# Rebalancing the expert stage, the lane-boundary setup and the gated combine of the tail across ScalarE and VectorE

A Trainium2 kernel in raw Bass, reviewed for correctness before it was run.

## The reference

~~~python
import numpy as np
import jax
import jax.numpy as jnp
def _softmax(x, axis=-1):
    return jax.nn.softmax(x, axis=axis)
def _gelu(x):
    return jax.nn.gelu(x, approximate=True)
def _silu(x):
    return jax.nn.silu(x)
def _sigmoid(x):
    return jax.nn.sigmoid(x)
def _layernorm(x, axis=-1, eps=1e-05):
    m = jnp.mean(x, axis=axis, keepdims=True)
    v = jnp.var(x, axis=axis, keepdims=True)
    return (x - m) / jnp.sqrt(v + eps)
def _scatter_add(tgt, idx, src, axis=0):
    return tgt.at[idx].add(src)
def _segment_sum(src, seg, n):
    return jax.ops.segment_sum(src, seg, n)
kernel_name = 'mk_lm_tower_d1_tok_ids256_r4_7fa771'
def setup_inputs(seed: int=0):
    np.random.seed(seed)
    _w = jnp.asarray
    def _rec_inputs():
        import jax
        import jax.numpy as jnp
        _rk = jax.random.key(seed)
        x = jax.random.randint(jax.random.fold_in(_rk, 1), (64, 256), 0, 4360, jnp.int32)
        return x
    x = _rec_inputs()
    def _L0_tok_setup():
        import jax, jax.numpy as jnp
        import numpy as np
        VOCAB = 4360
        PROJ = 64
        PAD_IDX = 0
        key = jax.random.key(seed)
        k1, k2 = jax.random.split(key)
        x = jax.random.randint(k1, (64, 512), 0, VOCAB, dtype=jnp.int64)
        W = jax.random.normal(k2, (PROJ, VOCAB), dtype=jnp.float32) * 0.02
        return {'x': x, 'W': W}
    _L0_tok_all = _L0_tok_setup()
    _L0_tok_in = {k: v for k, v in _L0_tok_all.items() if k in ('W',)}
    del _L0_tok_all
    def _L0_attn_setup():
        import jax, jax.numpy as jnp
        import numpy as np
        key = jax.random.key(seed)
        k1, k2 = jax.random.split(key)
        B, N, D = (4, 1024, 64)
        inp = jax.random.normal(k1, (B, N, D), dtype=jnp.float32)
        q_weight = jax.random.normal(k2, (D, D), dtype=jnp.float32)
        return {'input': inp, 'q_weight': q_weight}
    _L0_attn_all = _L0_attn_setup()
    _L0_attn_in = {k: v for k, v in _L0_attn_all.items() if k in ('q_weight',)}
    del _L0_attn_all
    def _L0_ffn_setup():
        import jax, jax.numpy as jnp
        import numpy as np
        B, N, D = (16, 1024, 64)
        NUM_EXPERTS, TOP_K, HEADS = (4, 2, 4)
        N_EDGES = 262144
        LN_EPS = 1e-05
        def _layernorm(x, g, b):
            mu = x.mean(-1, keepdims=True)
            var = ((x - mu) ** 2).mean(-1, keepdims=True)
            return (x - mu) * jax.lax.rsqrt(var + LN_EPS) * g + b
        def _forward(x, edge_index, W_gat, att_src, att_dst, b_gat, ln_gamma, ln_beta, W1, b1, W2, b2):
            Bc, Nc, Dc = x.shape
            M = Bc * Nc
            x_flat = x.reshape(M, Dc)
            h = (x_flat @ W_gat).reshape(M, HEADS, NUM_EXPERTS)
            loops = jnp.arange(M, dtype=edge_index.dtype)
            src = jnp.concatenate([edge_index[0], loops])
            dst = jnp.concatenate([edge_index[1], loops])
            a_src = (h * att_src).sum(-1)
            a_dst = (h * att_dst).sum(-1)
            e = jax.nn.leaky_relu(a_src[src] + a_dst[dst], negative_slope=0.2)
            e_max = jax.ops.segment_max(e, dst, num_segments=M)
            ee = jnp.exp(e - e_max[dst])
            denom = jax.ops.segment_sum(ee, dst, num_segments=M)
            alpha = ee / (denom[dst] + 1e-16)
            msg = h[src] * alpha[:, :, None]
            agg = jax.ops.segment_sum(msg, dst, num_segments=M).reshape(M, HEADS * NUM_EXPERTS) + b_gat
            scores = _layernorm(agg, ln_gamma, ln_beta).reshape(M, HEADS, NUM_EXPERTS).mean(1)
            scores = scores.reshape(Bc, Nc, NUM_EXPERTS)
            topk_s, topk_i = jax.lax.top_k(scores, TOP_K)
            w = jax.nn.softmax(topk_s, axis=-1)
            out = jnp.zeros_like(x)
            for ei in range(NUM_EXPERTS):
                g = jnp.where(topk_i == ei, w, 0.0).sum(-1)
                hh = jax.nn.gelu(x @ W1[ei] + b1[ei], approximate=False)
                out = out + g[..., None] * (hh @ W2[ei] + b2[ei])
            return out
        key = jax.random.key(seed)
        ks = jax.random.split(key, 8)
        s = 0.05
        return {'x': jax.random.normal(ks[0], (B, N, D), jnp.float32), 'W_gat': jax.random.normal(ks[1], (D, HEADS * NUM_EXPERTS), jnp.float32) * s, 'att_src': jax.random.normal(ks[2], (HEADS, NUM_EXPERTS), jnp.float32) * s, 'att_dst': jax.random.normal(ks[3], (HEADS, NUM_EXPERTS), jnp.float32) * s, 'b_gat': jnp.zeros((HEADS * NUM_EXPERTS,), jnp.float32), 'ln_gamma': jnp.ones((HEADS * NUM_EXPERTS,), jnp.float32), 'ln_beta': jnp.zeros((HEADS * NUM_EXPERTS,), jnp.float32), 'W1': jax.random.normal(ks[4], (NUM_EXPERTS, D, 2 * D), jnp.float32) * s, 'b1': jnp.zeros((NUM_EXPERTS, 2 * D), jnp.float32), 'W2': jax.random.normal(ks[5], (NUM_EXPERTS, 2 * D, D), jnp.float32) * s, 'b2': jnp.zeros((NUM_EXPERTS, D), jnp.float32), 'edge_index': jax.random.randint(ks[6], (2, N_EDGES), 0, B * N, jnp.int32)}
    _L0_ffn_all = _L0_ffn_setup()
    _L0_ffn_in = {k: v for k, v in _L0_ffn_all.items() if k in ('W_gat', 'att_src', 'att_dst', 'b_gat', 'ln_gamma', 'ln_beta', 'W1', 'b1', 'W2', 'b2', 'edge_index')}
    del _L0_ffn_all
    return {'x': x, 'L0_tok_W': _L0_tok_in['W'], 'L0_attn_q_weight': _L0_attn_in['q_weight'], 'L0_ffn_W_gat': _L0_ffn_in['W_gat'], 'L0_ffn_att_src': _L0_ffn_in['att_src'], 'L0_ffn_att_dst': _L0_ffn_in['att_dst'], 'L0_ffn_b_gat': _L0_ffn_in['b_gat'], 'L0_ffn_ln_gamma': _L0_ffn_in['ln_gamma'], 'L0_ffn_ln_beta': _L0_ffn_in['ln_beta'], 'L0_ffn_W1': _L0_ffn_in['W1'], 'L0_ffn_b1': _L0_ffn_in['b1'], 'L0_ffn_W2': _L0_ffn_in['W2'], 'L0_ffn_b2': _L0_ffn_in['b2'], 'L0_ffn_edge_index': _L0_ffn_in['edge_index']}
def reference(x, L0_tok_W, L0_attn_q_weight, L0_ffn_W_gat, L0_ffn_att_src, L0_ffn_att_dst, L0_ffn_b_gat, L0_ffn_ln_gamma, L0_ffn_ln_beta, L0_ffn_W1, L0_ffn_b1, L0_ffn_W2, L0_ffn_b2, L0_ffn_edge_index):
    import jax
    import jax.numpy as jnp
    def _L0_tok_ref(x, W):
        import jax, jax.numpy as jnp
        import numpy as np
        VOCAB = 4360
        PROJ = 64
        PAD_IDX = 0
        out = jnp.take(W.T, x, axis=0)
        mask = (x != PAD_IDX)[..., None]
        return jnp.where(mask, out, jnp.zeros((), dtype=out.dtype))
    def _L0_attn_ref(input, q_weight):
        import jax, jax.numpy as jnp
        import numpy as np
        query = jnp.einsum('bnd,de->bne', input, q_weight)
        att = jax.nn.sigmoid(jnp.einsum('bnd,bmd->bnm', query, input))
        value = jnp.einsum('bnm,bmd->bnd', att, input)
        return value
    def _L0_ffn_ref(x, W_gat, att_src, att_dst, b_gat, ln_gamma, ln_beta, W1, b1, W2, b2, edge_index):
        import jax, jax.numpy as jnp
        import numpy as np
        B, N, D = (16, 1024, 64)
        NUM_EXPERTS, TOP_K, HEADS = (4, 2, 4)
        N_EDGES = 262144
        LN_EPS = 1e-05
        def _layernorm(x, g, b):
            mu = x.mean(-1, keepdims=True)
            var = ((x - mu) ** 2).mean(-1, keepdims=True)
            return (x - mu) * jax.lax.rsqrt(var + LN_EPS) * g + b
        def _forward(x, edge_index, W_gat, att_src, att_dst, b_gat, ln_gamma, ln_beta, W1, b1, W2, b2):
            Bc, Nc, Dc = x.shape
            M = Bc * Nc
            x_flat = x.reshape(M, Dc)
            h = (x_flat @ W_gat).reshape(M, HEADS, NUM_EXPERTS)
            loops = jnp.arange(M, dtype=edge_index.dtype)
            src = jnp.concatenate([edge_index[0], loops])
            dst = jnp.concatenate([edge_index[1], loops])
            a_src = (h * att_src).sum(-1)
            a_dst = (h * att_dst).sum(-1)
            e = jax.nn.leaky_relu(a_src[src] + a_dst[dst], negative_slope=0.2)
            e_max = jax.ops.segment_max(e, dst, num_segments=M)
            ee = jnp.exp(e - e_max[dst])
            denom = jax.ops.segment_sum(ee, dst, num_segments=M)
            alpha = ee / (denom[dst] + 1e-16)
            msg = h[src] * alpha[:, :, None]
            agg = jax.ops.segment_sum(msg, dst, num_segments=M).reshape(M, HEADS * NUM_EXPERTS) + b_gat
            scores = _layernorm(agg, ln_gamma, ln_beta).reshape(M, HEADS, NUM_EXPERTS).mean(1)
            scores = scores.reshape(Bc, Nc, NUM_EXPERTS)
            topk_s, topk_i = jax.lax.top_k(scores, TOP_K)
            w = jax.nn.softmax(topk_s, axis=-1)
            out = jnp.zeros_like(x)
            for ei in range(NUM_EXPERTS):
                g = jnp.where(topk_i == ei, w, 0.0).sum(-1)
                hh = jax.nn.gelu(x @ W1[ei] + b1[ei], approximate=False)
                out = out + g[..., None] * (hh @ W2[ei] + b2[ei])
            return out
        return _forward(x, edge_index, W_gat, att_src, att_dst, b_gat, ln_gamma, ln_beta, W1, b1, W2, b2)
    h = _L0_tok_ref(x, L0_tok_W)
    h = h + _L0_attn_ref(_layernorm(h, axis=-1), L0_attn_q_weight)
    h = h + _L0_ffn_ref(_layernorm(h, axis=-1), L0_ffn_W_gat, L0_ffn_att_src, L0_ffn_att_dst, L0_ffn_b_gat, L0_ffn_ln_gamma, L0_ffn_ln_beta, L0_ffn_W1, L0_ffn_b1, L0_ffn_W2, L0_ffn_b2, L0_ffn_edge_index)
    return h
_drawn_inputs = setup_inputs
def setup_inputs(seed=0):
    import zlib
    import numpy as np
    out = dict(_drawn_inputs(seed))
    spreads = {'L0_ffn_b_gat': (0.0, 0.8),
     'L0_ffn_ln_gamma': (1.0, 0.6),
     'L0_ffn_ln_beta': (0.0, 0.8),
     'L0_ffn_b1': (0.0, 0.8),
     'L0_ffn_b2': (0.0, 0.8)}
    factors = {'L0_ffn_W_gat': 8.0,
     'L0_ffn_att_src': 8.0,
     'L0_ffn_att_dst': 8.0,
     'L0_ffn_W1': 8.0,
     'L0_ffn_W2': 8.0}
    for name, (base, spread) in spreads.items():
        noise = np.random.default_rng([zlib.crc32(name.encode()), seed]).standard_normal(out[name].shape)
        drawn = base * np.exp(spread * noise) if base else spread * noise
        out[name] = jnp.asarray(drawn.astype(out[name].dtype))
    for name, factor in factors.items():
        out[name] = (out[name] * factor).astype(out[name].dtype)
    return out
~~~

## The kernel before

This version passed the check below.

Parts that the change does not touch are left out, as marked.

~~~python
from contextlib import ExitStack
import concourse.bass as bass
from concourse import mybir
import numpy as np
ALU = mybir.AluOpType
ACT = mybir.ActivationFunctionType
AX = mybir.AxisListType
F32 = mybir.dt.float32
BF16 = mybir.dt.bfloat16
I32 = mybir.dt.int32
U32 = mybir.dt.uint32
P = 128
BIG = 1.0e38
LN_EPS = 1e-5
DEN_EPS = 1e-16
SLOPE = 0.2
TAB_W = 32
SUM_W = 20
ROW_W = 24
def build(nc, tok, emb, qw, wgat, att_src, att_dst, b_gat, gamma, beta, w1, b1, w2, b2, esrc, edst, out):
    NB = tok.shape[1]
    NTOK = P * NB
    D = emb.shape[1]
    HE = wgat.shape[1]
    EX, HID = w1.shape[1], w1.shape[2]
    HD = HE // EX
    EB = esrc.shape[1]
    NSLOT = P * (EB + NB)
    LANE = NSLOT // P
    FLAG = NTOK
    BATCHES = NB // 2
    GRP = 4
    STEPS = EB // BATCHES // GRP
    HALF = STEPS // 2 * GRP
    HPAIR, CODED = 8, 3
    CH = LANE // P
    assert (D, HE, EX, HID) == (64, 16, 4, 128) and NB == P and STEPS == 8
    assert CH == HALF + 1 and CH * P == LANE and HD * (EX + 1) == SUM_W
    srt = nc.dram_tensor("sorted_sources", [NSLOT, 1], I32, kind="Internal").ap()
    table = nc.dram_tensor("node_table", [NTOK, TAB_W], F32, kind="Internal").ap()
    rows = nc.dram_tensor("slot_rows", [NSLOT + P, ROW_W], F32, kind="Internal").ap()
    yexp = nc.dram_tensor("expert_rows", [P, NB, EX * D], F32, kind="Internal").ap()
    with ExitStack() as ctx:
        def sb(name, shape, dt=F32):
            return ctx.enter_context(nc.sbuf_tensor(name, shape, dt))
        def ps(name, shape, dt=F32):
            return ctx.enter_context(nc.psum_tensor(name, shape, dt))
        def sem(name):
            return ctx.enter_context(nc.semaphore(name))
# ... lines 50 to 72 left out
        X = sb("X", [P, NB + 2, D])
# ... lines 74 to 165 left out
        TB = 16
# ... lines 167 to 260 left out
        lane_carryT = sem("lane_carryT")
        mend_idx = sem("mend_idx")
        mend_expo = sem("mend_expo")
        mend_exp = sem("mend_exp")
        mend_ready = sem("mend_ready")
        mend_in = sem("mend_in")
        mend_out = sem("mend_out")
        tidx_ready = sem("tidx_ready")
        tail_rows = [sem(f"tail_rows{s}") for s in range(2)]
        dve_tail = sem("dve_tail")
        y_loaded = [sem(f"y_loaded{s}") for s in range(2)]
        tail_var = sem("tail_var")
        tail_std = sem("tail_std")
        tail_sub = sem("tail_sub")
        tail_exp = sem("tail_exp")
        out_ready = sem("out_ready")
        out_stored = [sem(f"out_stored{s}") for s in range(2)]
        block = ctx.enter_context(nc.Block())
        TAIL = 29
        PREP2 = 8
        class Chain:
            def __init__(self, eng, s, base=0):
                self.eng, self.s, self.base, self.n, self.at = eng, s, base, 0, 0
            def turn(self, i, per_turn):
                self.at, self.per, self.n = i * per_turn, per_turn, 0
            def mark(self, ins):
                ins.then_inc(self.s, 1)
                self.n += 1
                return self.at + (self.base + self.n)
            def step(self, ins):
                self.eng.wait_ge(self.s, self.mark(ins))
            def end_turn(self, turns):
                assert self.n == self.per, (self.n, self.per)
                self.at, self.base, self.n = 0, self.base + turns * self.per, 0
        def lone_wait(eng, s, value):
            eng.wait_ge(s, value)
# ... lines 297 to 300 left out
        def _(sp):
            sp.dma_start(dst, edst).then_inc(edges_in, 16)
            sp.dma_start(ids[:, 0:NB], tok).then_inc(loaded, 16)
            sp.dma_start(w1_s[:, :, :], w1).then_inc(table_stored, 16)
            sp.dma_start(w2_s[:, :, :], w2).then_inc(orow_stored[0], 16)
            sp.dma_start(b1_s[:, :], b1).then_inc(orow_stored[1], 16)
            sp.dma_start(b2_s[:, :], b2).then_inc(y_stored, 16)
            for t, a in ((att_s[:, 0, :], att_src), (att_s[:, 1, :], att_dst), (gate_p[:, 0, :], b_gat),
                         (gate_p[:, 1, :], gamma), (gate_p[:, 2, :], beta)):
                sp.dma_start(t, a.broadcast_to([P, HE])).then_inc(loaded, 16)
            sp.wait_ge(consts2, 3)
            sp.dma_start(rows[NSLOT:NSLOT + P, :], ones_f[:, 0:ROW_W]).then_inc(spare_rows, 16)
            sp.wait_ge(blank_ready, 1)
            sp.dma_start(srt[:, :].rearrange("(p t) o -> p (t o)", p=P), srt_s[:, 0:LANE]).then_inc(list_blank, 16)
            tab_v = table.rearrange("(k p) f -> p k f", p=P)
            with sp.Fori(0, BATCHES) as i:
                sp.wait_ge(table_ready, i + 1)
                sp.dma_start(tab_v[:, bass.ds(i * 2, 2), :], tabt[:, :, :]).then_inc(table_stored, 16)
            for s in range(2):
                sp.wait_ge(scattered[s], 16 + BATCHES * HALF * 16)
            sp.dma_start(srt_s[:, 0:LANE], srt[:, :].rearrange("(p t) o -> p (t o)", p=P)).then_inc(sorted_in, 16)
            rows_v = rows[0:NSLOT, :].rearrange("(p t) f -> p t f", p=P)
            with sp.Fori(0, BATCHES) as i:
                for s in range(2):
                    sp.wait_ge(orow_ready, i * 2 + (s + 2))
                    sp.dma_start(rows_v[:, bass.ds(i * (2 * CH) + s * CH, CH), :],
                                 orow[:, s, :, :]).then_inc(orow_stored[s], 16)
                sp.wait_ge(y_ready, i + 2)
                sp.dma_start(yexp[:, bass.ds(i * 2, 2), :], y_out[:, :, :]).then_inc(y_stored, 16)
            sp.wait_ge(y_stored, 16 + BATCHES * 16)
            with sp.Fori(0, NB // TB // 2) as i:
                for s in range(2):
                    sp.wait_ge(tidx_ready, i * 2 + (s + 1))
                    sp.dma_start(y_ring[:, s, :, :],
                                 yexp[:, bass.ds(i * (2 * TB) + s * TB, TB), :]).then_inc(y_loaded[s], 16)
        @block.gpsimd
        def _(pool):
            pool.iota(iota2[:, :, :], [[1, P], [0, 2]], base=0, channel_multiplier=0,
                      allow_small_or_imprecise_dtypes=True).then_inc(consts, 1)
            for s in range(2):
                pool.dma_start(src[:, s * (EB // 2):(s + 1) * (EB // 2)], esrc[:, s * (EB // 2):(s + 1) * (EB // 2)]
                               ).then_inc(scattered[s], 16)
            pool.memset(ident_b[:, :], 0.0).then_inc(consts2, 1)
# ... lines 344 to 346 left out
            pool.wait_ge(consts2, 3)
            pool.affine_select(out=ident_b[:, :], in_=ident_b[:, :], compare_op=ALU.not_equal, fill=1.0, base=0,
                               pattern=[[-1, P]], channel_multiplier=1).then_inc(consts, 1)
            pool.affine_select(out=ident_f[:, :], in_=ident_f[:, :], compare_op=ALU.not_equal, fill=1.0, base=0,
# ... lines 351 to 353 left out
            pool.iota(flat_id[:, :], [[1, P]], base=0, channel_multiplier=P,
                      allow_small_or_imprecise_dtypes=True).then_inc(consts, 1)
            pool.memset(srt_s[:, :], FLAG).then_inc(blank_ready, 1)
            pool.memset(diff, 0.0).then_inc(diff_made, 1)
            for n, (base, half) in enumerate(((0, 0.5), (1, -0.5), (1 - P, 0.5))):
# ... lines 359 to 380 left out
            with pool.Fori(0, BATCHES) as i:
                for s in range(2):
                    lone_wait(pool, sidx_ready, i * 2 + (s + 2))
                    for c in range(HALF):
                        pool.indirect_dma_start(srt, bass.IndirectOffsetOnAxis(ap=sidx[:, s, c:c + 1], axis=0),
                                                spay[:, s, c:c + 1], None).then_inc(scattered[s], 16)
            pool.wait_ge(first_ready, 1)
            pool.wait_ge(table_stored, 16 + BATCHES * 16)
            pool.indirect_dma_start(first_row[:, :], None, table,
                                    bass.IndirectOffsetOnAxis(ap=first_u[:, 0:1], axis=0)).then_inc(first_in, 16)
            with pool.Fori(0, BATCHES) as i:
                for s in range(2):
# ... lines 393 to 399 left out
            pool.wait_ge(spare_rows, 16)
            pool.wait_ge(mend_idx, 1)
            pool.indirect_dma_start(mrow[:, :], None, rows,
                                    bass.IndirectOffsetOnAxis(ap=mendu[:, 0:1], axis=0)).then_inc(mend_in, 16)
            pool.wait_ge(mend_ready, 1)
            pool.indirect_dma_start(rows, bass.IndirectOffsetOnAxis(ap=mendu[:, 1:2], axis=0),
                                    mout[:, :], None).then_inc(mend_out, 16)
            pool.wait_ge(mend_out, 16)
            with pool.Fori(0, NB // TB // 2) as i:
                for s in range(2):
                    lone_wait(pool, tidx_ready, i * 2 + (s + 1))
                    for c in range(TB):
                        pool.indirect_dma_start(trow[:, s, c, :], None, rows,
# ... lines 413 to 415 left out
        def _(pe):
# ... lines 417 to 509 left out
            pe.matmul(ps_y[:, 0, 0:P], zero_b[:, :], zero_b[:, :], start=True, stop=True,
                      skip_group_check=True).then_inc(y_mm, 1)
            with pe.Fori(0, BATCHES) as i:
                pe.wait_ge(hid_ready, i * EX + 1)
                for e in range(EX):
                    pe.matmul(ps_hid[e], w1_s[:, e, :], xn2T[:, bass.ds(i * (2 * P), 2 * P)],
                              start=True, stop=True).then_inc(hid_mm, 1)
                pe.wait_ge(y_ready, i + 1)
                for a in range(2):
                    for e in range(EX):
                        if a == 0:
                            pe.wait_ge(hid_ready, i * EX + (e + 2))
                        pe.matmul(ps_y[:, a, e * D:(e + 1) * D], hid[:, e, a * P:(a + 1) * P], w2_s[:, e, :],
                                  start=True, stop=False)
                        last = pe.matmul(ps_y[:, a, e * D:(e + 1) * D], ones_f[0:1, :], b2_s[0:1, e * D:(e + 1) * D],
                                         start=False, stop=True)
                last.then_inc(y_mm, 1)
            pe.wait_ge(lane_ends, 1)
            for n in range(3):
# ... lines 529 to 534 left out
        def _(act):
# ... lines 536 to 541 left out
            for s in range(2):
                act.activation(eidx[:, s, :], ids[:, 2 * s:2 * s + 2], ACT.Copy).then_inc(eidx_ready, 1)
            act.wait_ge(prep, 4)
            act.activation(minus_hi, digit_i, ACT.Copy, bias=0.5, scale=-1.0).then_inc(code_steps, 1)
            act.wait_ge(code_steps, 1)
            act.wait_ge(iota_ready, 1)
            with act.Fori(0, NB // 4) as i:
                for s in range(2):
                    act.wait_ge(emb_rows[s], i * 32 + 32)
                    for a in range(2):
                        k = i * 4 + (2 * s + a)
                        act.activation(X[:, bass.ds(k, 1), :].rearrange("p o d -> p (o d)"), erow[:, s, a, :],
                                       ACT.Copy, scale=keep[:, bass.ds(k, 1)]).then_inc(emb_kept, 1)
                    act.activation(eidx[:, s, :], ids[:, bass.ds(i * 4 + (4 + 2 * s), 2)], ACT.Copy
                                   ).then_inc(eidx_ready, 1)
# ... lines 557 to 563 left out
            act.wait_ge(hist_done, EB // 16 + 2)
            act.activation(code_sum[:, 1, :], ps_code[1], ACT.Copy).then_inc(code_ready, 1)
            def copy_hiT(grp, s):
                act.wait_ge(hiT_mm, grp + 1)
                act.activation(hiT_b[:, :, :], ps_hiT[:, s, :, :], ACT.Copy)
                act.activation(hiT[:, s, :, :], ps_hiT[:, s, :, :], ACT.Copy).then_inc(hiT_ready, 1)
            def std_of(i, n):
                act.wait_ge(var_ready, i * 2 + (n + 1))
                act.activation(std[:, n, :], vare[:, n, :], ACT.Sqrt).then_inc(std_ready, 1)
            def attend(i, t):
                if t == 7:
                    act.wait_ge(normT_mm, i * 2 + 1)
                    act.activation(xnT[:, :], ps_tr[0:D, 0:2 * P], ACT.Copy).then_inc(normT_ready, 1)
                if t == 11:
                    act.wait_ge(q_mm, i + 1)
                    act.activation(qT[:, :], ps_tr[0:D, 256:512], ACT.Copy).then_inc(q_ready, 1)
                if t == 15:
                    act.wait_ge(score_mm, i + 1)
# ... lines 582 to 584 left out
                if t == 27:
                    act.wait_ge(normT_mm, i * 2 + 2)
                    act.activation(xnT2[:, :], ps_tr[0:D, 0:2 * P], ACT.Copy).then_inc(normT_ready, 1)
                if t == 29:
                    act.wait_ge(normT_ready, i * 2 + 2)
# ... lines 590 to 592 left out
            with act.Fori(0, BATCHES) as i:
                std_of(i, 0)
                for g in range(STEPS):
                    s = g % 2
                    for b in range(GRP):
# ... lines 598 to 600 left out
                        act.wait_ge(counted, i * (STEPS * GRP) + (GRP * g + b + 1))
                        act.activation(count[:, b, :], ps_cnt[b % 2], ACT.Copy).then_inc(count_ready, 1)
                        attend(i, GRP * g + b)
            act.wait_ge(slot_mm, EB + 1)
            act.activation(hid[:, 0, 0:EX], b1_s[:, :], ACT.Copy).then_inc(hid_ready, 1)
            act.activation(y_out[:, 0, 0:EX], b1_s[:, :], ACT.Copy).then_inc(y_ready, 1)
            act.activation(orow[:, 0, 0, 0:EX], b1_s[:, :], ACT.Copy).then_inc(orow_ready, 1)
            with act.Fori(0, BATCHES) as i:
                for s in range(2):
                    act.wait_ge(expo_ready, i * 2 + (s + 1))
                    act.activation(ex[:, s, :, :], expo[:, s, :, :], ACT.Exp).then_inc(exp_ready, 1)
                    act.wait_ge(run_ready, i * 2 + (s + 1))
                    act.wait_ge(orow_stored[s], i * 16 + 16)
                    act.activation(orow[:, s, :, 0:SUM_W].rearrange("p t f -> p f t"),
                                   run[:, s, :, 1:CH + 1], ACT.Copy)
                    act.activation(orow[:, s, :, SUM_W:ROW_W].rearrange("p t f -> p f t"),
                                   mx[:, s, :, 1:CH + 1], ACT.Copy).then_inc(orow_ready, 1)
                act.wait_ge(y_mm, i + 1)
                for e in range(EX):
                    act.wait_ge(hid_mm, i * EX + (e + 1))
                    act.activation(hid[:, e, :], ps_hid[e], ACT.Gelu, bias=b1_s[:, e:e + 1]).then_inc(hid_ready, 1)
                act.wait_ge(y_mm, i + 2)
                act.wait_ge(y_stored, i * 16 + 16)
                act.activation(y_out[:, :, :], ps_y, ACT.Copy).then_inc(y_ready, 1)
            act.wait_ge(lane_expo, 1)
            act.activation(lexp[:, :, :], lexp[:, :, :], ACT.Exp).then_inc(lane_exp, 1)
            act.wait_ge(mend_expo, 1)
            act.activation(mexp[:, :, :], mexp[:, :, :], ACT.Exp).then_inc(mend_exp, 1)
            out_v = out.rearrange("(k p) d -> p k d", p=P)
            with act.Fori(0, NB // TB // 2) as i:
                for s in range(2):
                    act.wait_ge(tail_var, i * 2 + (s + 1))
                    act.activation(red[:, 3, :], red[:, 2, :], ACT.Sqrt).then_inc(tail_std, 1)
                    act.wait_ge(tail_sub, i * 2 + (s + 1))
                    act.activation(gate[:, :, :], sc4[:, :, :], ACT.Exp).then_inc(tail_exp, 1)
                    act.wait_ge(out_ready, i * 2 + (s + 1))
                    act.dma_start(out_v[:, bass.ds(i * (2 * TB) + s * TB, TB), :], o_ring[:, s, :, :]
                                  ).then_inc(out_stored[s], 16)
            for s in range(2):
                act.wait_ge(out_stored[s], 16 + NB // TB // 2 * 16)
        @block.vector
        def _(dve):
            V = nc.vector
            c = Chain(dve, prep)
            c.mark(V.memset(ids[:, NB:NB + 4], 0))
            dve.wait_ge(loaded, 16 * 6)
            c.mark(V.tensor_scalar(keep[:, 0:NB], ids[:, 0:NB], 0, None, ALU.not_equal))
            c.mark(V.memset(digit[:, EB // 2:EB // 2 + 4, :, :], 0.0))
            dve.wait_ge(edges_in, 16)
            c.step(V.tensor_scalar(digit_i, dst, 7, None, ALU.logical_shift_right))
            c.step(V.tensor_copy(digit[:, 0:EB // 2, 0, :], digit_i.rearrange("p (a b) -> p a b", b=2)))
            c.step(V.tensor_scalar(low_i, dst, P - 1, None, ALU.bitwise_and))
            c.step(V.tensor_copy(digit[:, 0:EB // 2, 1, :], low_i.rearrange("p (a b) -> p a b", b=2)))
            dve.wait_ge(consts, 6)
# ... lines 655 to 661 left out
            with dve.Fori(0, EB // 64) as i:
                for j in range(4):
# ... lines 664 to 668 left out
                    V.tensor_tensor(hot16[:, j % 2, own:HPAIR, 1], iota2[:, :, :].unsqueeze(1).broadcast_to(full),
                                    low.unsqueeze(2).broadcast_to(full), ALU.is_equal).then_inc(hot_ready, 1)
            dve.wait_ge(hist_done, EB // 16 + 2)
            V.tensor_copy(code_sum[:, 0, :], ps_code[0]).then_inc(hot_ready, 1)
# ... lines 673 to 704 left out
            def layer_norm_stats(chain, n):
# ... lines 706 to 708 left out
                chain.step(V.bn_aggr(mv[:, n, 1, :], stats[:, n, 1, :]))
                V.tensor_scalar(vare[:, n, :], mv[:, n, :, 1], LN_EPS, None, ALU.add).then_inc(var_ready, 1)
            def layer_norm(i, n, to):
                dve.wait_ge(std_ready, i * 2 + (n + 1))
# ... lines 713 to 717 left out
            def attend(i, t):
# ... lines 719 to 728 left out
                if t == 29:
# ... lines 730 to 734 left out
                    for n in range(2):
                        a.mark(V.tensor_tensor(hatt[:, n, :, :], hv,
                                               att_s[:, n, :].unsqueeze(1).broadcast_to([P, 2, HE]), ALU.mult))
                    dve.wait_ge(dve_att, a.at + (a.base + a.n))
                    for n in range(2):
                        m = V.tensor_reduce(tabt[:, :, SUM_W + n * HD:SUM_W + (n + 1) * HD],
# ... lines 741 to 783 left out
            c2.step(V.tensor_scalar(node[:, 1, CH:CH + 1], ps_tr[:, 0:1], -1.0, None, ALU.add))
            V.tensor_scalar(first_u[:, :], node[:, 1, CH:CH + 1], 0.0, None, ALU.max).then_inc(first_ready, 1)
            for s in range(2):
                c2.mark(V.memset(keep4[:, s, :, 0:1], 0.0))
# ... lines 788 to 793 left out
            c2.step(V.tensor_copy(ad[:, 1, :, CH], first_row[:, SUM_W + HD:SUM_W + 2 * HD]))
            def stream_index(chain, s, at):
                sv = srt_s[:, bass.ds(at, CH)]
                chain.mark(V.tensor_copy(start[:, s, 0:1], node[:, 1 - s, CH:CH + 1]))
                chain.step(V.tensor_scalar(start[:, s, 1:CH + 1], sv, FLAG, None, ALU.is_ge))
                chain.step(V.tensor_tensor_scan(node[:, s, :], ones_f[:, 0:CH + 1], start[:, s, :], 0.0,
                                                ALU.mult, ALU.add))
                chain.step(V.scalar_tensor_tensor(self_id[:, s, :], node[:, s, 1:CH + 1], -float(FLAG),
                                                  start[:, s, 1:CH + 1], ALU.add, ALU.mult))
                V.tensor_tensor(gidx[:, s, :], self_id[:, s, :], sv, ALU.add).then_inc(gidx_ready, 1)
            dve.wait_ge(sorted_in, 16)
            stream_index(c2, 0, 0)
            stream_index(c2, 1, CH)
            st = Chain(dve, dve_str)
            with dve.Fori(0, BATCHES) as i:
                st.turn(i, 36)
                for s in range(2):
                    r = 1 - s
                    at = i * (2 * CH) + s * CH
                    sv = srt_s[:, bass.ds(at, CH)].unsqueeze(1).broadcast_to([P, HD, CH])
                    dve.wait_ge(orow_ready, i * 2 + (s + 1))
                    st.mark(V.tensor_scalar(keep4[:, s, :, 1:CH + 1], sv, FLAG, None, ALU.is_lt))
                    st.mark(V.tensor_scalar(neg4[:, s, :, 1:CH + 1], sv, FLAG, -BIG, ALU.is_ge, ALU.mult))
                    st.mark(V.tensor_copy(ad_in[:, s, :, 0], ad[:, r, :, CH]))
                    st.mark(V.tensor_copy(e_in[:, s, :, 0], mx[:, r, :, CH]))
                    st.mark(V.tensor_copy(add[:, s, :, 0], run[:, r, :, CH]))
                    dve.wait_ge(gathered[s], i * (CH * 16) + CH * 16)
                    g_t = grow[:, s, :, :].rearrange("p t f -> p f t")
                    st.step(V.scalar_tensor_tensor(ad_in[:, s, :, 1:CH + 1], sv, FLAG,
                                                   g_t[:, SUM_W + HD:SUM_W + 2 * HD, :], ALU.is_ge, ALU.mult))
                    flat = lambda t: t[:, s, :, :].rearrange("p f t -> p (f t)")
# ... lines 825 to 832 left out
                    st.step(V.tensor_tensor(expo[:, s, 0:HD, :], mx[:, s, :, 0:CH], mx[:, s, :, 1:CH + 1],
                                            ALU.subtract))
                    V.tensor_scalar(expo[:, s, 0:HD, :], expo[:, s, 0:HD, :], 0.0, None, ALU.min
                                    ).then_inc(expo_ready, 1)
                    dve.wait_ge(exp_ready, i * 2 + (s + 1))
                    fan = [P, HD, EX + 1, CH]
                    st.mark(V.tensor_tensor(decay[:, s, :, 1:CH + 1].rearrange("p (h e) t -> p h e t", h=HD),
                                            ex[:, s, 0:HD, :].unsqueeze(2).broadcast_to(fan),
                                            keep4[:, s, :, 1:CH + 1].unsqueeze(2).broadcast_to(fan), ALU.mult))
                    st.step(V.tensor_tensor(add[:, s, :, 1:CH + 1].rearrange("p (h e) t -> p h e t", h=HD),
                                            g_t[:, 0:SUM_W, :].rearrange("p (h e) t -> p h e t", h=HD),
                                            ex[:, s, HD:2 * HD, :].unsqueeze(2).broadcast_to(fan), ALU.mult))
                    stream_index(st, s, at + 2 * CH)
                    V.tensor_tensor_scan(flat(run), flat(decay), flat(add), 0.0, ALU.mult, ALU.add
                                         ).then_inc(run_ready, 1)
                    dve.wait_ge(run_ready, i * 2 + (s + 1))
                st.end_turn(BATCHES)
            m_ = Chain(dve, dve_mend)
            m_.step(V.tensor_scalar(key, srt_s[:, 0:LANE], float(FLAG), float(LANE), ALU.is_lt, ALU.mult))
            m_.step(V.tensor_tensor(key, key, col_no[:, :], ALU.add))
            m_.step(V.tensor_reduce(fstart[:, :], key, AX.X, ALU.min))
            V.tensor_scalar(lane_sum[:, 2, :], fstart[:, 0:1].broadcast_to([P, SUM_W]), float(LANE), None, ALU.is_lt)
            V.tensor_copy(lane_sum[:, 1, :].rearrange("p (h e) -> p h e", h=HD),
                          mx[:, 1, :, CH:CH + 1].broadcast_to([P, HD, EX + 1]))
            V.tensor_copy(lane_sum[:, 0, :], run[:, 1, :, CH]).then_inc(lane_ends, 1)
            m_.step(V.tensor_tensor(mendq[:, 0:1], slot_base[:, :], fstart[:, :], ALU.add))
            m_.mark(V.tensor_tensor(mendq[:, 1:2], trash[:, :], mendq[:, 0:1], ALU.subtract))
            m_.step(V.tensor_scalar(mendq[:, 2:3], fstart[:, :], 0.0, None, ALU.is_equal))
            m_.mark(V.scalar_tensor_tensor(mendq[:, 3:4], mendq[:, 1:2], mendq[:, 2:3], mendq[:, 0:1],
                                           ALU.mult, ALU.add))
            m_.mark(V.tensor_scalar(mendu[:, 0:1], mendq[:, 0:1], 0.0, None, ALU.max))
            dve.wait_ge(dve_mend, m_.n)
            V.tensor_copy(mendu[:, 1:2], mendq[:, 3:4]).then_inc(mend_idx, 1)
            m_.mark(V.memset(lmax[:, 0:1], -BIG))
            m_.mark(V.memset(lsum[:, 0:1], 0.0))
            dve.wait_ge(lane_endsT, 1)
            m_.step(V.tensor_copy(laneT[:, :, :], ps_tr[0:SUM_W, 0:3 * P].rearrange("p (n l) -> p n l", n=3)))
            m_.step(V.tensor_scalar(lneg[:, :], laneT[:, 2, :], -BIG, None, ALU.mult))
            m_.step(V.tensor_tensor_scan(lmax[:, 1:P + 1], lneg[:, :], laneT[:, 1, :], -BIG, ALU.add, ALU.max))
            m_.mark(V.tensor_tensor(lexp[:, 1, :], laneT[:, 1, :], lmax[:, 1:P + 1], ALU.subtract))
            m_.step(V.tensor_tensor(lexp[:, 0, :], lmax[:, 0:P], lmax[:, 1:P + 1], ALU.subtract))
            V.tensor_scalar(lexp[:, 0, :], lexp[:, 0, :], 0.0, None, ALU.min).then_inc(lane_expo, 1)
            m_.step(V.tensor_scalar(lneg[:, :], laneT[:, 2, :], -1.0, 1.0, ALU.mult, ALU.add))
            dve.wait_ge(lane_exp, 1)
            m_.mark(V.tensor_tensor(lexp[:, 0, :], lexp[:, 0, :], lneg[:, :], ALU.mult))
            m_.step(V.tensor_tensor(lexp[:, 1, :], lexp[:, 1, :], laneT[:, 0, :], ALU.mult))
            V.tensor_tensor_scan(lsum[:, 1:P + 1], lexp[:, 0, :], lexp[:, 1, :], 0.0, ALU.mult, ALU.add
                                 ).then_inc(lane_carry, 1)
            dve.wait_ge(lane_carryT, 1)
            m_.step(V.tensor_copy(carry[:, :, :],
                                  ps_sc[:, 0, 0:64].rearrange("p (n f) -> p n f", n=2)[:, :, 0:SUM_W]))
            dve.wait_ge(mend_in, 16)
# ... lines 885 to 887 left out
            V.tensor_tensor(mexp[:, 0, :], cmax, mmax[:, :], ALU.subtract)
            V.tensor_tensor(mexp[:, 1, :], mrow[:, SUM_W:ROW_W], mmax[:, :], ALU.subtract).then_inc(mend_expo, 1)
            dve.wait_ge(mend_exp, 1)
            for n, part in ((0, carry[:, 0, :]), (1, mrow[:, 0:SUM_W])):
                m_.mark(V.tensor_tensor(mtmp[:, n, :].rearrange("p (h e) -> p h e", h=HD),
                                        part.rearrange("p (h e) -> p h e", h=HD),
                                        mexp[:, n, :].unsqueeze(2).broadcast_to([P, HD, EX + 1]), ALU.mult))
            dve.wait_ge(dve_mend, m_.n)
            V.tensor_tensor(mout[:, 0:SUM_W], mtmp[:, 0, :], mtmp[:, 1, :], ALU.add).then_inc(mend_ready, 1)
            for s in range(2):
                V.tensor_copy(tidx[:, s, :], endT[:, s * TB:(s + 1) * TB]).then_inc(tidx_ready, 1)
            t_ = Chain(dve, dve_tail)
            hs = lambda t: t.rearrange("p k (h e) -> p k h e", h=HD)
            with dve.Fori(0, NB // TB // 2) as i:
                t_.turn(i, 2 * TAIL)
                for s in range(2):
                    n0 = t_.n
                    dve.wait_ge(tail_rows[s], i * (TB * 16) + TB * 16)
                    sums = hs(trow[:, s, :, 0:SUM_W])
                    t_.step(V.tensor_scalar(den[:, :, :], sums[:, :, :, EX], DEN_EPS, None, ALU.add))
                    t_.step(V.reciprocal(den[:, :, :], den[:, :, :]))
                    t_.step(V.tensor_tensor(agg[:, :, :, :], sums[:, :, :, 0:EX],
                                            den[:, :, :].unsqueeze(3).broadcast_to([P, TB, HD, EX]), ALU.mult))
                    ag = agg[:, :, :, :].rearrange("p k h e -> p k (h e)")
                    over_k = lambda v: v.unsqueeze(1).broadcast_to([P, TB, HE])
                    over_f = lambda v: v.unsqueeze(2).broadcast_to([P, TB, HE])
                    t_.step(V.tensor_tensor(ag, ag, over_k(gate_p[:, 0, :]), ALU.add))
                    t_.step(V.tensor_reduce(red[:, 0, :], ag, AX.X, ALU.add))
                    t_.step(V.tensor_scalar(red[:, 1, :], red[:, 0, :], 1.0 / HE, None, ALU.mult))
                    t_.step(V.tensor_tensor(ag, ag, over_f(red[:, 1, :]), ALU.subtract))
                    t_.step(V.tensor_tensor(sq[:, :, :], ag, ag, ALU.mult))
                    t_.step(V.tensor_reduce(red[:, 0, :], sq[:, :, :], AX.X, ALU.add))
                    V.tensor_scalar(red[:, 2, :], red[:, 0, :], 1.0 / HE, LN_EPS, ALU.mult, ALU.add
                                    ).then_inc(tail_var, 1)
                    dve.wait_ge(tail_std, i * 2 + (s + 1))
                    t_.step(V.reciprocal(red[:, 4, :], red[:, 3, :]))
                    t_.step(V.tensor_tensor(ag, ag, over_f(red[:, 4, :]), ALU.mult))
                    t_.step(V.tensor_tensor(ag, ag, over_k(gate_p[:, 1, :]), ALU.mult))
                    t_.step(V.tensor_tensor(ag, ag, over_k(gate_p[:, 2, :]), ALU.add))
                    t_.step(V.tensor_reduce(sc4[:, :, :], agg[:, :, :, :].rearrange("p k h e -> p k e h"), AX.X, ALU.add))
                    t_.step(V.tensor_scalar(sc4[:, :, :], sc4[:, :, :], 1.0 / HD, None, ALU.mult))
                    pair = [P, TB, EX, EX]
                    other = sc4[:, :, :].unsqueeze(2).broadcast_to(pair)
                    own = sc4[:, :, :].unsqueeze(3).broadcast_to(pair)
                    t_.mark(V.tensor_tensor(dif[:, :, :, :], other, own, ALU.is_equal))
                    t_.step(V.tensor_reduce(red[:, 5, :], sc4[:, :, :], AX.X, ALU.max))
                    dif_f = dif[:, :, :, :].rearrange("p k e o -> p k (e o)")
                    t_.mark(V.tensor_tensor(dif_f, dif_f, over_k(tie[:, :, :].rearrange("p e o -> p (e o)")), ALU.mult))
                    t_.step(V.tensor_tensor(agg[:, :, :, :], other, own, ALU.is_gt))
                    V.tensor_tensor(sc4[:, :, :], sc4[:, :, :], red[:, 5, :].unsqueeze(2).broadcast_to([P, TB, EX]),
                                    ALU.subtract).then_inc(tail_sub, 1)
                    t_.step(V.tensor_tensor(dif_f, dif_f, ag, ALU.add))
                    t_.step(V.tensor_reduce(rank[:, :, :], dif[:, :, :, :], AX.X, ALU.add))
                    dve.wait_ge(tail_exp, i * 2 + (s + 1))
                    t_.step(V.scalar_tensor_tensor(gate[:, :, :], rank[:, :, :], 1.5, gate[:, :, :], ALU.is_lt, ALU.mult))
                    t_.step(V.tensor_reduce(red[:, 0, :], gate[:, :, :], AX.X, ALU.add))
                    t_.step(V.reciprocal(red[:, 1, :], red[:, 0, :]))
                    t_.step(V.tensor_tensor(gate[:, :, :], gate[:, :, :],
                                            red[:, 1, :].unsqueeze(2).broadcast_to([P, TB, EX]), ALU.mult))
                    dve.wait_ge(y_loaded[s], i * 16 + 16)
                    t_.step(V.tensor_tensor(gated.rearrange("p k e d -> p (k e) d"),
                                            y_ring[:, s, :, :].rearrange("p k (e d) -> p (k e) d", e=EX),
                                            gate[:, :, :].rearrange("p k e -> p (k e)").unsqueeze(2
                                            ).broadcast_to([P, TB * EX, D]), ALU.mult))
                    V.tensor_copy(tidx[:, s, :], endT[:, bass.ds(i * (2 * TB) + (2 + s) * TB, TB)]).then_inc(tidx_ready, 1)
                    dve.wait_ge(out_stored[s], i * 16 + 16)
                    t_.mark(V.tensor_tensor(o_half[:, 0, :, :], gated[:, :, 0, :], gated[:, :, 1, :], ALU.add))
                    t_.step(V.tensor_tensor(o_half[:, 1, :, :], gated[:, :, 2, :], gated[:, :, 3, :], ALU.add))
                    t_.step(V.tensor_tensor(o_half[:, 0, :, :], o_half[:, 0, :, :], o_half[:, 1, :, :], ALU.add))
                    V.tensor_tensor(o_ring[:, s, :, :], o_half[:, 0, :, :],
                                    X[:, bass.ds(i * (2 * TB) + s * TB, TB), :], ALU.add).then_inc(out_ready, 1)
                    assert t_.n - n0 == TAIL, t_.n - n0
                t_.end_turn(NB // TB // 2)
NAMES = ["x", "L0_tok_W", "L0_attn_q_weight", "L0_ffn_W_gat", "L0_ffn_att_src", "L0_ffn_att_dst", "L0_ffn_b_gat",
         "L0_ffn_ln_gamma", "L0_ffn_ln_beta", "L0_ffn_W1", "L0_ffn_b1", "L0_ffn_W2", "L0_ffn_b2"]
def kernel(**inputs):
    import concourse.bacc as bacc
    from concourse.bass_utils import run_bass_kernel_spmd
    x, emb, qw, wgat, asrc, adst, bgat, gamma, beta, w1, b1, w2, b2 = (np.asarray(inputs[n]) for n in NAMES)
    edges = np.asarray(inputs["L0_ffn_edge_index"])
# ... lines 968 to 987 left out
    args = [nc.dram_tensor("in_" + k, v.shape, mybir.dt.from_np(v.dtype), kind="ExternalInput").ap()
            for k, v in arrays.items()]
    shape = (x.size, emb.shape[0])
    args.append(nc.dram_tensor("result", shape, F32, kind="ExternalOutput").ap())
# ... lines 992 to 995 left out
~~~

## The change

The change shortens the end of the kernel. ScalarE and the SP queue run the expert feed-forward step between the two half-turns of the streaming loop, and the lane-boundary indices are computed before that loop instead of after it. In the tail, the mean subtraction becomes one fused operation, the division by the head count moves into the scale of the exponential, and ScalarE multiplies the fourth expert's rows while VectorE multiplies the other three. Two new semaphores, `gate_ready` and `last_gated`, hand the gate to ScalarE and the fourth product back to VectorE.

~~~diff
--- before.py
+++ after.py
@@ -272,12 +272,14 @@
         tail_var = sem("tail_var")
         tail_std = sem("tail_std")
         tail_sub = sem("tail_sub")
         tail_exp = sem("tail_exp")
+        gate_ready = sem("gate_ready")
+        last_gated = sem("last_gated")
         out_ready = sem("out_ready")
         out_stored = [sem(f"out_stored{s}") for s in range(2)]
         block = ctx.enter_context(nc.Block())
-        TAIL = 29
+        TAIL = 28
         PREP2 = 8
         class Chain:
             def __init__(self, eng, s, base=0):
                 self.eng, self.s, self.base, self.n, self.at = eng, s, base, 0, 0
@@ -324,11 +326,13 @@
                 for s in range(2):
                     sp.wait_ge(orow_ready, i * 2 + (s + 2))
                     sp.dma_start(rows_v[:, bass.ds(i * (2 * CH) + s * CH, CH), :],
                                  orow[:, s, :, :]).then_inc(orow_stored[s], 16)
-                sp.wait_ge(y_ready, i + 2)
-                sp.dma_start(yexp[:, bass.ds(i * 2, 2), :], y_out[:, :, :]).then_inc(y_stored, 16)
+                    if s == 0:
+                        sp.wait_ge(y_ready, i + 2)
+                        sp.dma_start(yexp[:, bass.ds(i * 2, 2), :], y_out[:, :, :]).then_inc(y_stored, 16)
             sp.wait_ge(y_stored, 16 + BATCHES * 16)
+            sp.wait_ge(mend_out, 16)
             with sp.Fori(0, NB // TB // 2) as i:
                 for s in range(2):
                     sp.wait_ge(tidx_ready, i * 2 + (s + 1))
                     sp.dma_start(y_ring[:, s, :, :],
@@ -614,15 +618,17 @@
                     act.activation(orow[:, s, :, 0:SUM_W].rearrange("p t f -> p f t"),
                                    run[:, s, :, 1:CH + 1], ACT.Copy)
                     act.activation(orow[:, s, :, SUM_W:ROW_W].rearrange("p t f -> p f t"),
                                    mx[:, s, :, 1:CH + 1], ACT.Copy).then_inc(orow_ready, 1)
-                act.wait_ge(y_mm, i + 1)
-                for e in range(EX):
-                    act.wait_ge(hid_mm, i * EX + (e + 1))
-                    act.activation(hid[:, e, :], ps_hid[e], ACT.Gelu, bias=b1_s[:, e:e + 1]).then_inc(hid_ready, 1)
-                act.wait_ge(y_mm, i + 2)
-                act.wait_ge(y_stored, i * 16 + 16)
-                act.activation(y_out[:, :, :], ps_y, ACT.Copy).then_inc(y_ready, 1)
+                    if s == 0:
+                        act.wait_ge(y_mm, i + 1)
+                        for e in range(EX):
+                            act.wait_ge(hid_mm, i * EX + (e + 1))
+                            act.activation(hid[:, e, :], ps_hid[e], ACT.Gelu, bias=b1_s[:, e:e + 1]
+                                           ).then_inc(hid_ready, 1)
+                        act.wait_ge(y_mm, i + 2)
+                        act.wait_ge(y_stored, i * 16 + 16)
+                        act.activation(y_out[:, :, :], ps_y, ACT.Copy).then_inc(y_ready, 1)
             act.wait_ge(lane_expo, 1)
             act.activation(lexp[:, :, :], lexp[:, :, :], ACT.Exp).then_inc(lane_exp, 1)
             act.wait_ge(mend_expo, 1)
             act.activation(mexp[:, :, :], mexp[:, :, :], ACT.Exp).then_inc(mend_exp, 1)
@@ -631,9 +637,15 @@
                 for s in range(2):
                     act.wait_ge(tail_var, i * 2 + (s + 1))
                     act.activation(red[:, 3, :], red[:, 2, :], ACT.Sqrt).then_inc(tail_std, 1)
                     act.wait_ge(tail_sub, i * 2 + (s + 1))
-                    act.activation(gate[:, :, :], sc4[:, :, :], ACT.Exp).then_inc(tail_exp, 1)
+                    act.activation(gate[:, :, :], sc4[:, :, :], ACT.Exp, scale=1.0 / HD).then_inc(tail_exp, 1)
+                    act.wait_ge(gate_ready, i * 2 + (s + 1))
+                    act.wait_ge(y_loaded[s], i * 16 + 16)
+                    for k in range(TB):
+                        m = act.activation(gated[:, k, EX - 1, :], y_ring[:, s, k, (EX - 1) * D:EX * D], ACT.Copy,
+                                           scale=gate[:, k, EX - 1:EX])
+                    m.then_inc(last_gated, 1)
                     act.wait_ge(out_ready, i * 2 + (s + 1))
                     act.dma_start(out_v[:, bass.ds(i * (2 * TB) + s * TB, TB), :], o_ring[:, s, :, :]
                                   ).then_inc(out_stored[s], 16)
             for s in range(2):
@@ -803,8 +815,21 @@
                 V.tensor_tensor(gidx[:, s, :], self_id[:, s, :], sv, ALU.add).then_inc(gidx_ready, 1)
             dve.wait_ge(sorted_in, 16)
             stream_index(c2, 0, 0)
             stream_index(c2, 1, CH)
+            m_ = Chain(dve, dve_mend)
+            m_.step(V.tensor_scalar(key, srt_s[:, 0:LANE], float(FLAG), float(LANE), ALU.is_lt, ALU.mult))
+            m_.step(V.tensor_tensor(key, key, col_no[:, :], ALU.add))
+            m_.step(V.tensor_reduce(fstart[:, :], key, AX.X, ALU.min))
+            m_.mark(V.tensor_scalar(lane_sum[:, 2, :], fstart[:, 0:1].broadcast_to([P, SUM_W]), float(LANE), None, ALU.is_lt))
+            m_.step(V.tensor_tensor(mendq[:, 0:1], slot_base[:, :], fstart[:, :], ALU.add))
+            m_.mark(V.tensor_tensor(mendq[:, 1:2], trash[:, :], mendq[:, 0:1], ALU.subtract))
+            m_.step(V.tensor_scalar(mendq[:, 2:3], fstart[:, :], 0.0, None, ALU.is_equal))
+            m_.mark(V.scalar_tensor_tensor(mendq[:, 3:4], mendq[:, 1:2], mendq[:, 2:3], mendq[:, 0:1],
+                                           ALU.mult, ALU.add))
+            m_.mark(V.tensor_scalar(mendu[:, 0:1], mendq[:, 0:1], 0.0, None, ALU.max))
+            dve.wait_ge(dve_mend, m_.n)
+            V.tensor_copy(mendu[:, 1:2], mendq[:, 3:4]).then_inc(mend_idx, 1)
             st = Chain(dve, dve_str)
             with dve.Fori(0, BATCHES) as i:
                 st.turn(i, 36)
                 for s in range(2):
@@ -846,24 +871,11 @@
                     V.tensor_tensor_scan(flat(run), flat(decay), flat(add), 0.0, ALU.mult, ALU.add
                                          ).then_inc(run_ready, 1)
                     dve.wait_ge(run_ready, i * 2 + (s + 1))
                 st.end_turn(BATCHES)
-            m_ = Chain(dve, dve_mend)
-            m_.step(V.tensor_scalar(key, srt_s[:, 0:LANE], float(FLAG), float(LANE), ALU.is_lt, ALU.mult))
-            m_.step(V.tensor_tensor(key, key, col_no[:, :], ALU.add))
-            m_.step(V.tensor_reduce(fstart[:, :], key, AX.X, ALU.min))
-            V.tensor_scalar(lane_sum[:, 2, :], fstart[:, 0:1].broadcast_to([P, SUM_W]), float(LANE), None, ALU.is_lt)
             V.tensor_copy(lane_sum[:, 1, :].rearrange("p (h e) -> p h e", h=HD),
                           mx[:, 1, :, CH:CH + 1].broadcast_to([P, HD, EX + 1]))
             V.tensor_copy(lane_sum[:, 0, :], run[:, 1, :, CH]).then_inc(lane_ends, 1)
-            m_.step(V.tensor_tensor(mendq[:, 0:1], slot_base[:, :], fstart[:, :], ALU.add))
-            m_.mark(V.tensor_tensor(mendq[:, 1:2], trash[:, :], mendq[:, 0:1], ALU.subtract))
-            m_.step(V.tensor_scalar(mendq[:, 2:3], fstart[:, :], 0.0, None, ALU.is_equal))
-            m_.mark(V.scalar_tensor_tensor(mendq[:, 3:4], mendq[:, 1:2], mendq[:, 2:3], mendq[:, 0:1],
-                                           ALU.mult, ALU.add))
-            m_.mark(V.tensor_scalar(mendu[:, 0:1], mendq[:, 0:1], 0.0, None, ALU.max))
-            dve.wait_ge(dve_mend, m_.n)
-            V.tensor_copy(mendu[:, 1:2], mendq[:, 3:4]).then_inc(mend_idx, 1)
             m_.mark(V.memset(lmax[:, 0:1], -BIG))
             m_.mark(V.memset(lsum[:, 0:1], 0.0))
             dve.wait_ge(lane_endsT, 1)
             m_.step(V.tensor_copy(laneT[:, :, :], ps_tr[0:SUM_W, 0:3 * P].rearrange("p (n l) -> p n l", n=3)))
@@ -912,10 +924,9 @@
                     over_k = lambda v: v.unsqueeze(1).broadcast_to([P, TB, HE])
                     over_f = lambda v: v.unsqueeze(2).broadcast_to([P, TB, HE])
                     t_.step(V.tensor_tensor(ag, ag, over_k(gate_p[:, 0, :]), ALU.add))
                     t_.step(V.tensor_reduce(red[:, 0, :], ag, AX.X, ALU.add))
-                    t_.step(V.tensor_scalar(red[:, 1, :], red[:, 0, :], 1.0 / HE, None, ALU.mult))
-                    t_.step(V.tensor_tensor(ag, ag, over_f(red[:, 1, :]), ALU.subtract))
+                    t_.step(V.scalar_tensor_tensor(ag, over_f(red[:, 0, :]), -1.0 / HE, ag, ALU.mult, ALU.add))
                     t_.step(V.tensor_tensor(sq[:, :, :], ag, ag, ALU.mult))
                     t_.step(V.tensor_reduce(red[:, 0, :], sq[:, :, :], AX.X, ALU.add))
                     V.tensor_scalar(red[:, 2, :], red[:, 0, :], 1.0 / HE, LN_EPS, ALU.mult, ALU.add
                                     ).then_inc(tail_var, 1)
@@ -924,9 +935,8 @@
                     t_.step(V.tensor_tensor(ag, ag, over_f(red[:, 4, :]), ALU.mult))
                     t_.step(V.tensor_tensor(ag, ag, over_k(gate_p[:, 1, :]), ALU.mult))
                     t_.step(V.tensor_tensor(ag, ag, over_k(gate_p[:, 2, :]), ALU.add))
                     t_.step(V.tensor_reduce(sc4[:, :, :], agg[:, :, :, :].rearrange("p k h e -> p k e h"), AX.X, ALU.add))
-                    t_.step(V.tensor_scalar(sc4[:, :, :], sc4[:, :, :], 1.0 / HD, None, ALU.mult))
                     pair = [P, TB, EX, EX]
                     other = sc4[:, :, :].unsqueeze(2).broadcast_to(pair)
                     own = sc4[:, :, :].unsqueeze(3).broadcast_to(pair)
                     t_.mark(V.tensor_tensor(dif[:, :, :, :], other, own, ALU.is_equal))
@@ -941,18 +951,21 @@
                     dve.wait_ge(tail_exp, i * 2 + (s + 1))
                     t_.step(V.scalar_tensor_tensor(gate[:, :, :], rank[:, :, :], 1.5, gate[:, :, :], ALU.is_lt, ALU.mult))
                     t_.step(V.tensor_reduce(red[:, 0, :], gate[:, :, :], AX.X, ALU.add))
                     t_.step(V.reciprocal(red[:, 1, :], red[:, 0, :]))
-                    t_.step(V.tensor_tensor(gate[:, :, :], gate[:, :, :],
-                                            red[:, 1, :].unsqueeze(2).broadcast_to([P, TB, EX]), ALU.mult))
+                    V.tensor_tensor(gate[:, :, :], gate[:, :, :],
+                                    red[:, 1, :].unsqueeze(2).broadcast_to([P, TB, EX]), ALU.mult
+                                    ).then_inc(gate_ready, 1)
+                    dve.wait_ge(gate_ready, i * 2 + (s + 1))
                     dve.wait_ge(y_loaded[s], i * 16 + 16)
-                    t_.step(V.tensor_tensor(gated.rearrange("p k e d -> p (k e) d"),
-                                            y_ring[:, s, :, :].rearrange("p k (e d) -> p (k e) d", e=EX),
-                                            gate[:, :, :].rearrange("p k e -> p (k e)").unsqueeze(2
-                                            ).broadcast_to([P, TB * EX, D]), ALU.mult))
-                    V.tensor_copy(tidx[:, s, :], endT[:, bass.ds(i * (2 * TB) + (2 + s) * TB, TB)]).then_inc(tidx_ready, 1)
+                    for e in range(EX - 1):
+                        t_.mark(V.tensor_tensor(gated[:, :, e, :], y_ring[:, s, :, e * D:(e + 1) * D],
+                                                gate[:, :, e:e + 1].broadcast_to([P, TB, D]), ALU.mult))
+                    dve.wait_ge(dve_tail, t_.at + (t_.base + t_.n - 1))
                     dve.wait_ge(out_stored[s], i * 16 + 16)
                     t_.mark(V.tensor_tensor(o_half[:, 0, :, :], gated[:, :, 0, :], gated[:, :, 1, :], ALU.add))
+                    dve.wait_ge(last_gated, i * 2 + (s + 1))
+                    V.tensor_copy(tidx[:, s, :], endT[:, bass.ds(i * (2 * TB) + (2 + s) * TB, TB)]).then_inc(tidx_ready, 1)
                     t_.step(V.tensor_tensor(o_half[:, 1, :, :], gated[:, :, 2, :], gated[:, :, 3, :], ALU.add))
                     t_.step(V.tensor_tensor(o_half[:, 0, :, :], o_half[:, 0, :, :], o_half[:, 1, :, :], ALU.add))
                     V.tensor_tensor(o_ring[:, s, :, :], o_half[:, 0, :, :],
                                     X[:, bass.ds(i * (2 * TB) + s * TB, TB), :], ALU.add).then_inc(out_ready, 1)
~~~

## The check

The check is the build for the chip, then a run in the instruction-level simulator with its race detector on. The run must end, and the outputs must be finite and agree with the reference within bounds. The ways it can end:

A. it passes
B. a data race: two accesses to the same memory (SBUF, PSUM or DRAM) that nothing orders, a PSUM bank conflict among them
C. a semaphore race: a wait that different increments can meet, or an increment or clear that is not ordered with a wait and can change what the wait sees
D. deadlock or hang: instructions wait on each other for ever, whether the build finds the cycle, the simulator stops, or the run times out
E. NaN or inf turns up in an output or on the way
F. wrong values: finite, but they differ from the reference by more than the check allows
G. a read of memory that was never written or still holds another tile's data, or an access out of bounds
H. the build refuses the kernel: no space, an operand or instruction that the hardware rules do not allow, or a check of the builder such as low-precision accumulation
I. the chip stops the program with an error

## The review, before the run

**Tail counts.** The marks on `dve_tail` per half-turn are: eight up to the second reduce, five up to the `sc4` reduce, four up to `is_gt`, two for the rank, and three for gate, sum and reciprocal. That is 22. The three expert products make 25, and the three `o_half` operations make 28. `TAIL = 28` holds, and so does 56 per turn.

**`gated`, experts 0 to 2 (least trusted).** VectorE writes the products as marks 23, 24 and 25 of a half-turn. The next wait is `dve.wait_ge(dve_tail, t_.at + (t_.base + t_.n - 1))`, which asks for 24.
- That covers experts 0 and 1, which is all that `o_half[:, 0]` reads.
- `o_half[:, 1]` then reads `gated[:, :, 2, :]`, the product of mark 25.
- The waits in between are `out_stored[s]`, met by increments from before this half-turn, and `last_gated`.
- `last_gated` comes from ScalarE, which waited on `gate_ready`. VectorE raised that before the three products, so it says nothing about mark 25.
- The first wait that includes 25 is the one inside `t_.step` for `o_half[:, 1]`, after the read has been issued.

The old code used `t_.step` on the single product, so this ordering is lost. Two VectorE operations stand between writer and reader. The Trainium skill's VectorE page says the drain does not make a same-engine read-after-write safe, though one intervening operation removed the stale read in its measurement. A detector that orders by semaphores gets no such credit. The rest of the file never relies on spacing: `mendq[:, 3:4]` has an operation between write and read, yet `dve.wait_ge(dve_mend, m_.n)` stands there. The scan into `run` is also waited on before its later reader.

**`gated`, expert 3.** ScalarE writes after `gate_ready`, and VectorE reads after `last_gated`. The next turn's write waits for a later `gate_ready`. Ordered.

**`y_ring`.** The refill waits on `tidx_ready`, now raised after `last_gated`. ScalarE's reads are therefore over. VectorE's reads precede the copy that raises it, and completion is in order. Both engines wait on `y_loaded[s]` at `i * 16 + 16`. Safe.

**`gate`.** The next Exp waits on `tail_sub`, raised long after VectorE's reads. Safe.

**Partial-count wait.** All increments of `dve_tail` come from VectorE in order. `hid_mm` is already waited on at partial counts. No semaphore race.

**Streaming stage.** ScalarE and SP moved the expert step consistently behind `s == 0`. The counts `y_ready` i+2, `y_mm` i+1 and i+2, and `y_stored` i*16+16 are unchanged. PE needs nothing from the second half-turn, so there is no cycle. The last `orow` store now follows the last `y_out` store, and `sp.wait_ge(mend_out, 16)` adds an order before the `y_ring` loads.

**Early lane setup.** `srt_s` is ready after `sorted_in`. Chain `m_` has its own semaphore and keeps counting after the loop. Row 2 of `lane_sum` stays untouched until `lane_ends`. `key` is a view whose storage is not shown. If it shared bytes with a streaming buffer, the move would race with gathers already released by `gidx_ready`. The early `mend_idx` no longer holds back the mend gather, so pool must wait on `orow_stored` in its hidden lines.

**Numerics.** Scaling by 1/4 is exact, so ranks and ties do not change. `(red * -1/16) + ag` is the same mean subtraction. The ScalarE Copy with a `[P, 1]` scale has a precedent in `X`.

**Shapes.** `gate[:, :, e:e + 1].broadcast_to([P, TB, D])` matches both other operands. No new PSUM use and no unwritten read found.

Chances: A 0.24, B 0.66, C 0.03, D 0.02, E 0.01, F 0.02, G 0.01, H 0.01, I 0.00.

Forecast: B.

## The result

The version failed with a data race.

~~~text
RaceCondition: Single-core race (core 0)
READ(big) without proper synchronization with prior op WRITE(big) which is DVE instruction #9983, but this READ is only synchronized with DVE instructions through #9982.
Prior Instruction I-2713 : DVE TensorTensor out=[dt.float32@big_set+8320:[[16384, 128], [256, 16], [1, 64]]] in=[dt.float32@big_set+128:[[16384, 128], [256, 16], [1, 64]], dt.float32@gate_set+2:[[64, 128], [4, 16], [0, 64]]] op=AluOpType.mult  update:S[dve_tail]++1
Current Instruction I-2729 : DVE TensorTensor out=[dt.float32@big_set+15360:[[16384, 128], [1, 1024]]] in=[dt.float32@big_set+8320:[[16384, 128], [256, 16], [1, 64]], dt.float32@big_set+8384:[[16384, 128], [256, 16], [1, 64]]] op=AluOpType.add  update:S[dve_tail]++1
~~~

## The repair

A later version passed the same check. Against the failing version:

~~~diff
--- before.py
+++ after.py
@@ -957,18 +957,19 @@
                                     ).then_inc(gate_ready, 1)
                     dve.wait_ge(gate_ready, i * 2 + (s + 1))
                     dve.wait_ge(y_loaded[s], i * 16 + 16)
                     for e in range(EX - 1):
                         t_.mark(V.tensor_tensor(gated[:, :, e, :], y_ring[:, s, :, e * D:(e + 1) * D],
                                                 gate[:, :, e:e + 1].broadcast_to([P, TB, D]), ALU.mult))
                     dve.wait_ge(dve_tail, t_.at + (t_.base + t_.n - 1))
                     dve.wait_ge(out_stored[s], i * 16 + 16)
                     t_.mark(V.tensor_tensor(o_half[:, 0, :, :], gated[:, :, 0, :], gated[:, :, 1, :], ALU.add))
+                    dve.wait_ge(dve_tail, t_.at + (t_.base + t_.n - 1))
                     dve.wait_ge(last_gated, i * 2 + (s + 1))
                     V.tensor_copy(tidx[:, s, :], endT[:, bass.ds(i * (2 * TB) + (2 + s) * TB, TB)]).then_inc(tidx_ready, 1)
                     t_.step(V.tensor_tensor(o_half[:, 1, :, :], gated[:, :, 2, :], gated[:, :, 3, :], ALU.add))
                     t_.step(V.tensor_tensor(o_half[:, 0, :, :], o_half[:, 0, :, :], o_half[:, 1, :, :], ALU.add))
                     V.tensor_tensor(o_ring[:, s, :, :], o_half[:, 0, :, :],
                                     X[:, bass.ds(i * (2 * TB) + s * TB, TB), :], ALU.add).then_inc(out_ready, 1)
                     assert t_.n - n0 == TAIL, t_.n - n0
                 t_.end_turn(NB // TB // 2)
 NAMES = ["x", "L0_tok_W", "L0_attn_q_weight", "L0_ffn_W_gat", "L0_ffn_att_src", "L0_ffn_att_dst", "L0_ffn_b_gat",
~~~

## Why

The fault is a missing wait between two VectorE operations of the tail. The loop `for e in range(EX - 1):` writes three products into `gated`, each through `t_.mark`, which raises `dve_tail` but waits for nothing.

**The count.** Within a half-turn the marks on `dve_tail` are:
- 22 up to and including `V.reciprocal(red[:, 1, :], red[:, 0, :])`;
- 23, 24 and 25 for the products of experts 0, 1 and 2;
- 26 and 27 for `o_half[:, 0]` and `o_half[:, 1]`;
- 28 for the final sum of the two halves.

For `s` = 0 of any trip, `dve.wait_ge(dve_tail, t_.at + (t_.base + t_.n - 1))` stands where `t_.n` is 25, so it asks for the trip's base plus 24. That is enough for `o_half[:, 0]`, which reads experts 0 and 1.

No later wait asks for mark 25 before `o_half[:, 1]` reads `gated[:, :, 2, :]`. `out_stored[s]` counts the output stores of earlier trips and a first 16 that must come from lines left out, since the closing wait asks for `16 + NB // TB // 2 * 16`; this half-turn's own store comes later. `last_gated` comes from ScalarE, which waited for `gate_ready`, and VectorE raised that before the three products. The wait inside the `t_.step` of `o_half[:, 1]` comes after the read has been issued.

**The message.** The addresses name this pair. The prior write takes its gate from `gate_set+2`, which is expert 2, and its input from `big_set+128`, which is `2 * D` into the first ring slot, so `s` is 0. Its output `big_set+8320` is one of the two inputs of the current add. The other input, `big_set+8384`, is 64 elements on and holds expert 3. The write is instruction #9983, and the read is "only synchronized with DVE instructions through #9982". That is mark 24 against mark 25. The message does not name the trip.

Before the change, one multiplication wrote all four experts through `t_.step`, so the whole of `gated` was waited for.

**The repair.** It is one line, the same wait expression placed again after the mark of `o_half[:, 0]`. There `t_.n` is 26, so the wait asks for the base plus 25, the product of expert 2. The read now waits for the completion of its writer. This is a cure, since a real semaphore wait now orders the pair. It also lets `o_half[:, 0]` start with the wait for 24, as before. Dropping the `- 1` from the first wait should also order the pair, at the price of a later start for `o_half[:, 0]` (not run).

**What has nothing to do with it.** The repair leaves everything else as it was and passes. That clears the expert step moved behind `s == 0`, the earlier chain `m_`, the fused mean subtraction, the `scale=1.0 / HD` in the exponential, the wait on `mend_out` and ScalarE's multiplication of the fourth expert.

**What is not settled.** The new wait also stands before the copy that raises `tidx_ready`, and so before the refill of `y_ring`. Whether the checker would have accepted the refill against expert 2's read of `y_ring` without that wait was not run.

## On a chip

Harm on a chip is possible but not shown. The Trainium skill's page "VectorE: DVE Perf Modes" measured stale same-engine reads between consecutive operations without a semaphore, but also found that one intervening operation removed them, and here two stand between: the `o_half[:, 0]` add and the `tidx` copy. This spacing would probably hide the fault, without any guarantee; the version was not run on a chip.

## The review in hindsight

The review forecast the right letter and named the exact pair. The step that decided it was to number the marks of a half-turn and put the partial wait beside them: "which asks for 24", against a read of "the product of mark 25".

It then closed each other wait on the path. Most usefully it followed `last_gated` back through ScalarE to `gate_ready` and noted that VectorE raised this before the products. Without that step, `last_gated` could have passed for an order on the whole of `gated`.

It also separated what a chip might forgive from what the check demands, and supported this from the file: `mendq[:, 3:4]` has an operation between write and read and is still waited for. The message, with #9982 against #9983, confirms the count.

Its doubts about `key` and about the order of the mend gather after `orow_stored` rested on lines that are left out. The repaired version kept both and passed.

## What to carry to other kernels

When one waited-for operation is split into several and the wait is shortened to "all but the last", find the reader of the last part and check that a wait for its mark stands before that reader. A wait on an increment that another engine's compute instruction makes covers that engine's compute up to the increment, but of the waiting engine's own work no more than what that engine had waited for, so follow it back to the increment it depends on. Other operations standing between writer and reader on VectorE are not an order for the race detector, even where a chip may return the right data.
